# A change to a kernel

A Trainium2 kernel in raw Bass. Each change is traced through the code before it is run; then its result is given, and at the end why.

## The inputs

From the reference program:

~~~python
kernel_name = 'mk_vit_tower_d1_tok_img256_r4_f80869'
~~~

The reference program's inputs, by name, type and shape:

~~~text
x: float32 [16, 1, 224, 224]
L0_tok_W: float32 [64, 64]
L0_tok_b: float32 [64]
L0_attn_W_ih: float32 [64, 64]
L0_attn_W_hh: float32 [64, 64]
L0_attn_b_ih: float32 [64]
L0_attn_b_hh: float32 [64]
L0_ffn_gate_w: float32 [64, 16]
L0_ffn_gate_b: float32 [16]
L0_ffn_w1: float32 [16, 64, 128]
L0_ffn_b1: float32 [16, 128]
L0_ffn_w2: float32 [16, 128, 64]
L0_ffn_b2: float32 [16, 64]
L0_ffn_gamma: float32 [64]
L0_ffn_beta: float32 [64]
~~~

## The kernel

This version passes the check below.

~~~python
import concourse.bass as bass
from concourse import mybir
from contextlib import ExitStack
def vit_tower_kernel(nc, x_in, tok_w, tok_b, w_ih, w_hh, b_ih, b_hh, gate_w, gate_b,
                     w1, b1, w2, b2, gamma, beta, out):
    f32 = mybir.dt.float32
    f32r = mybir.dt.float32r
    i32 = mybir.dt.int32
    ALU = mybir.AluOpType
    ACT = mybir.ActivationFunctionType
    X = mybir.AxisListType.X
    D = w_ih.shape[0]
    STEPS = out.shape[0]
    P = out.shape[1]
    TILES = out.shape[2]
    TOK = P * TILES
    HALF = TOK // 2
    E = w1.shape[1]
    Q = E // 2
    F = w1.shape[2]
    K_IN = tok_w.shape[0]
    PAIRS = (TILES + 1) // 2
    EVEN = 2 * PAIRS
    FIRST = P * PAIRS
    REST = TOK - FIRST
    EPS = 1e-5
    FAR = -1.0e30
    RING = 4
    LANES = 3
    PARTS = 2
    assert 2 * D == 128 and F == 128 and FIRST <= 512 and HALF <= 512 and EVEN * D <= 512
    assert Q % RING == 0 and (STEPS - 4) % 2 == 0
    gates_dram = nc.dram_tensor("gates_dram", (STEPS, E, EVEN * P), f32)
    h2_dram = nc.dram_tensor("h2_dram", (STEPS, P, TILES, D), f32)
    ctx = ExitStack()
    with ctx:
        def sb(name, shape, dt=f32):
            return ctx.enter_context(nc.sbuf_tensor(name, shape, dt))
        def ps(name, banks):
            return ctx.enter_context(nc.psum_tensor(name, [128, 512 * banks], f32))
        def sem(name):
            return ctx.enter_context(nc.semaphore(name))
        tokw = sb("tokw", [K_IN + 1, D])
        wih = sb("wih", [2 * D, 2 * D])
        whh = sb("whh", [2 * D, 2 * D])
        rbias = sb("rbias", [2 * D, 2])
        rb = sb("rb", [2 * D, 1])
        w1f = sb("w1f", [2 * D, E, F])
        w1hi = sb("w1hi", [2 * D, E, F], f32r)
        w1lo = sb("w1lo", [2 * D, E, F], f32r)
        gwf = sb("gwf", [2 * D, E])
        gwhl = sb("gwhl", [2 * D, 2 * E], f32r)
        b1c = sb("b1c", [F, E])
        w2s = sb("w2s", [F, E, D])
        b2c = sb("b2c", [2 * D, Q])
        gbias = sb("gbias", [P, E])
        gam = sb("gam", [P, D])
        bet = sb("bet", [P, D])
        ident = sb("ident", [128, 128])
        rank_i = sb("rank_i", [P, E], i32)
        rank = sb("rank", [P, E])
        nhalf = sb("nhalf", [P, TILES])
        total = sb("total", [P, LANES, TILES])
        cen = sb("cen", [P, LANES, TILES, D])
        sq = sb("sq", [P, LANES, TILES, D])
        sumsq = sb("sumsq", [P, LANES, TILES])
        var = sb("var", [P, LANES, TILES])
        inv_std = sb("inv_std", [P, LANES, TILES])
        xcur = sb("xcur", [K_IN + 1, TOK])
        h1 = [sb(f"h1_{i}", [P, TILES, D]) for i in range(2)]
        xn1 = sb("xn1", [P, EVEN, D])
        xn1t = sb("xn1t", [2 * D, FIRST])
        hid = sb("hid", [2 * D, FIRST])
        h2 = sb("h2", [P, TILES, D])
        x2 = sb("x2", [P, TILES, D])
        x2hl = sb("x2hl", [P, TILES, 2, D], f32r)
        xt = [sb(f"xt{i}", [2 * D, TOK], f32r) for i in range(2)]
        lg = sb("lg", [P, TILES, E])
        hit = sb("hit", [P, TILES, E])
        best = [sb(f"best{i}", [P, TILES, E]) for i in range(2)]
        tv = sb("tv", [P, 9, TILES])
        gates = sb("gates", [P, EVEN, E])
        gt = sb("gt", [2 * E, FIRST])
        spread = [sb(f"spread{i}", [2 * D, Q, TOK]) for i in range(2)]
        hexp = [sb(f"hexp{i}", [F, TOK]) for i in range(RING)]
        prod = [sb(f"prod{i}", [2 * D, TOK]) for i in range(RING)]
        acc = [sb(f"acc{i}", [2 * D, TOK]) for i in range(2)]
        y = sb("y", [P, TILES, D])
        h2c = sb("h2c", [P, TILES, D])
        h2b = sb("h2b", [P, TILES, D])
        yn = sb("yn", [P, TILES, D])
        yo = sb("yo", [P, TILES, D])
        pZ = [ps(f"pZ{i}", 2) for i in range(2)]
        pO = ps("pO", 2)
        pA = ps("pA", 1)
        pB = ps("pB", 1)
        class Chain:
            def __init__(self, name, stages):
                self.sem, self.stages = sem(name), stages.split()
            def wait(self, eng, step, stage):
                eng.wait_ge(self.sem, step * len(self.stages) + self.stages.index(stage) + 1)
        EMBED = Chain("embed_stage", "h1 sum center rstd norm turned xn1t")
        MIX = Chain("mix_stage", "pre hid hid_turned h2 sum center rstd x2 hi lo turned_a turned_b xt_a xt_b")
        GATE = Chain("gate_stage", "logits hi_part biased max1 hit1 ranked1 first1 best1 without "
                                   "max2 hit2 ranked2 first2 best2 diff exp den p1 p2 g1 g2 gates turned gt")
        CLOSE = Chain("close_stage", "turned y_even y sum center rstd norm gamma out")
        NORM = Chain("norm_stage", "square sumsq var")
        FILL = 3
        embed_loaded = sem("embed_weights_loaded")
        cell_loaded = sem("cell_and_gate_weights_loaded")
        experts_loaded = sem("expert_weights_loaded")
        xload = sem("x_loaded")
        consts = sem("constants_set")
        rb_set = sem("rb_set")
        rank_set = sem("rank_set")
        gw_split = sem("gate_w_split")
        w1_split = sem("w1_split")
        h1_kept = sem("h1_kept")
        h2_stored = sem("h2_stored")
        h2_loaded = sem("h2_loaded")
        h2b_set = sem("h2b_set")
        gt_stored = sem("gates_stored")
        spread_in = [sem(f"spread_loaded_{i}") for i in range(PARTS)]
        z_ready = sem("z_ready")
        h_ready = sem("h_ready")
        y_ready = sem("y_ready")
        p_ready = sem("product_ready")
        summed = sem("product_summed")
        stored = sem("out_stored")
        def halves(tensor):
            return tensor[:, :].rearrange("p (b c) -> p b c", b=2)[:, :, 0:HALF]
        def tiles_of(bank):
            return bank[0:P, 0:TILES * D].rearrange("p (i d) -> p i d", d=D)
        def lanes_of(embed=False, mix=False, close=False):
            return slice(0 if embed else 1 if mix else 2, 3 if close else 2 if mix else 1)
        def over_d(ap):
            return ap.unsqueeze(2).to_broadcast([P, TILES, D])
        def over_e(ap):
            return ap.unsqueeze(2).to_broadcast([P, TILES, E])
        def over_tiles(ap, n):
            return ap.unsqueeze(1).to_broadcast([P, TILES, n])
        def known(value, bound):
            return isinstance(value, int) and value < bound
        def run(eng, body):
            body(-2, 0, mix=True, embed=True)
            body(-1, 1, gate=True, mix=True, embed=True)
            body(0, 0, experts=True, gate=True, mix=True, embed=True)
            with eng.Fori(0, (STEPS - 4) // 2) as i:
                t = 2 * i + 1
                body(t, 1, experts=True, gate=True, mix=True, embed=True, close=True)
                body(t + 1, 0, experts=True, gate=True, mix=True, embed=True, close=True)
            body(STEPS - 3, 1, experts=True, gate=True, mix=True, close=True)
            body(STEPS - 2, 0, experts=True, gate=True, close=True)
            body(STEPS - 1, 1, experts=True, close=True)
        block = ctx.enter_context(nc.Block())
        embed_loads = [(tokw[0:K_IN, :], tok_w), (tokw[K_IN:K_IN + 1, :], tok_b.unsqueeze(0))]
        cell_loads, expert_loads = [], []
        for k in range(2):
            rows = slice(k * D, (k + 1) * D)
            cell_loads += [(wih[rows, rows], w_ih), (whh[rows, rows], w_hh),
                           (rbias[rows, 0:1], b_ih.unsqueeze(1)), (rbias[rows, 1:2], b_hh.unsqueeze(1)),
                           (gwf[rows, :], gate_w)]
            expert_loads += [(w1f[rows, :, :], w1)]
        cell_loads += [(gbias[:, :], gate_b.partition_broadcast(P))]
        expert_loads += [(b1c[:, :], b1), (w2s[:, :, :], w2), (b2c[:, :], b2),
                         (gam[:, :], gamma.partition_broadcast(P)), (bet[:, :], beta.partition_broadcast(P))]
        CELL_LOADED = 16 * len(cell_loads)
        EXPERTS_LOADED = 16 * len(expert_loads)
        fills = [(xcur[K_IN:K_IN + 1, :], 1.0), (wih[:, :], 0.0), (whh[:, :], 0.0), (ident[:, :], 0.0),
                 (xn1[:, :, :], 0.0), (nhalf[:, :], -0.5), (hid[:, :], 0.0), (gates[:, :, :], 0.0)]
        ONES_SET, ZEROS_SET, RANK_SET, IDENT_SET = 1, 3, len(fills) + 1, len(fills) + 2
        @block.sync
        def _(sp):
            def load_x(s):
                if not known(s, 1):
                    EMBED.wait(sp, s - 1, "h1")
                sp.dma_start(xcur[0:K_IN, :], x_in[:, bass.ds(s * TOK, TOK)]).then_inc(xload, 16)
            def keep_h2(s):
                MIX.wait(sp, s, "h2")
                sp.dma_start(h2_dram[bass.ds(s, 1), :, :, :].rearrange("s p i d -> (s p) i d"),
                             h2[:, :, :]).then_inc(h2_stored, 16)
            def fetch_h2(s):
                sp.wait_ge(h2_stored, 16 * s + 16)
                if not known(s, 1):
                    sp.wait_ge(h2b_set, s)
                sp.dma_start(h2c[:, :, :], h2_dram[bass.ds(s, 1), :, :, :].rearrange("s p i d -> (s p) i d"))\
                    .then_inc(h2_loaded, 16)
            def spread_gates(s, par):
                GATE.wait(sp, s, "gt")
                rows = gates_dram[bass.ds(s, 1), :, :].rearrange("s e (i c) -> (s e) i c", i=PAIRS)
                for k in range(2):
                    n = TILES // 2 + 1 - k
                    sp.dma_start(rows[:, 0:n, k * P:(k + 1) * P],
                                 gt[k * E:(k + 1) * E, 0:n * P].rearrange("e (i p) -> e i p", p=P))\
                        .then_inc(gt_stored, 16)
                sp.wait_ge(gt_stored, 32 * s + 32)
                if not known(s, 2):
                    sp.wait_ge(p_ready, (s - 1) * 2 * Q)
                for part in range(PARTS):
                    for k in range(2):
                        q0, n = part * (Q // PARTS), Q // PARTS
                        src = gates_dram[bass.ds(s, 1), :, 0:TOK].rearrange("s (q k) n -> k s q n", k=2)[k]
                        sp.dma_start(spread[par][k * D:(k + 1) * D, q0:q0 + n, :],
                                     src[:, q0:q0 + n, :].to_broadcast([D, n, TOK])).then_inc(spread_in[part], 16)
            def store(s):
                CLOSE.wait(sp, s, "out")
                sp.dma_start(out[bass.ds(s, 1), :, :, :].rearrange("s p i d -> (s p) i d"), yo[:, :, :])\
                    .then_inc(stored, 16)
            def body(t, par, experts=False, gate=False, mix=False, embed=False, close=False):
                if embed:
                    load_x(t + 3)
                if known(t, -1):
                    for dst, src in expert_loads:
                        sp.dma_start(dst, src).then_inc(experts_loaded, 16)
                if close:
                    fetch_h2(t - 1)
                if mix:
                    keep_h2(t + 2)
                if gate:
                    spread_gates(t + 1, 1 - par)
                if close:
                    store(t - 1)
            load_x(0)
            for dst, src in embed_loads:
                sp.dma_start(dst, src).then_inc(embed_loaded, 16)
            sp.wait_ge(consts, ZEROS_SET)
            for dst, src in cell_loads:
                sp.dma_start(dst, src).then_inc(cell_loaded, 16)
            run(sp, body)
            fetch_h2(STEPS - 1)
            store(STEPS - 1)
            sp.wait_ge(stored, 16 * STEPS)
        @block.gpsimd
        def _(pool):
            for k, (dst, value) in enumerate(fills):
                if k:
                    pool.wait_ge(consts, k)
                nc.gpsimd.memset(dst, value).then_inc(consts, 1)
            pool.wait_ge(consts, len(fills))
            nc.gpsimd.iota(rank_i[:, :], pattern=[[-1, E]], base=E, channel_multiplier=0).then_inc(consts, 1)
            pool.wait_ge(consts, RANK_SET)
            nc.gpsimd.affine_select(out=ident[:, :], in_=ident[:, :], compare_op=ALU.not_equal, fill=1.0,
                                    base=0, pattern=[[-1, 128]], channel_multiplier=1).then_inc(consts, 1)
            def rstd(chain, n, lane):
                NORM.wait(pool, n, "var")
                nc.gpsimd.tensor_tensor(inv_std[:, lane, :], var[:, lane, :], nhalf[:, :], ALU.pow)\
                    .then_inc(chain.sem, 1)
            def add(step, q, par):
                n = step * Q + q
                pool.wait_ge(p_ready, 2 * n + 2)
                if q == 0:
                    MIX.wait(pool, step, "xt_b")
                    sofar = xt[par][:, :].bitcast(f32)
                else:
                    pool.wait_ge(summed, n)
                    sofar = acc[par][:, :]
                nc.gpsimd.tensor_tensor(acc[par][:, :], sofar, prod[q % RING][:, :], ALU.add).then_inc(summed, 1)
            def add_beta(s):
                pool.wait_ge(experts_loaded, EXPERTS_LOADED)
                pool.wait_ge(h2_loaded, 16 * s + 16)
                if not known(s, 1):
                    CLOSE.wait(pool, s - 1, "out")
                nc.gpsimd.tensor_tensor(h2b[:, :, :], h2c[:, :, :], over_tiles(bet[:, :], D), ALU.add)\
                    .then_inc(h2b_set, 1)
            def body(t, par, experts=False, gate=False, mix=False, embed=False, close=False):
                for u in range(E):
                    if experts and u % 2 == 1:
                        if u > 1:
                            add(t, u // 2 - 1, par)
                        elif not known(t, 1):
                            add(t - 1, Q - 1, 1 - par)
                    if close and u == 2:
                        add_beta(t - 1)
                    if embed and u == 11:
                        rstd(EMBED, t + FILL, 0)
                    if mix and u == 12:
                        rstd(MIX, t + FILL, 1)
                    if close and u == 13:
                        rstd(CLOSE, t + FILL, 2)
            rstd(EMBED, 0, 0)
            run(pool, body)
            add(STEPS - 1, Q - 1, (STEPS - 1) % 2)
            add_beta(STEPS - 1)
            rstd(CLOSE, STEPS + FILL, 2)
        @block.scalar
        def _(act):
            def keep_h1(s, par):
                EMBED.wait(act, s, "h1")
                if not known(s, 2):
                    MIX.wait(act, s - 2, "h2")
                nc.scalar.activation(h1[par][:, :, :], tiles_of(pB), ACT.Copy).then_inc(h1_kept, 1)
            def keep_xt(s, par):
                MIX.wait(act, s, "turned_b")
                if not known(s, 2):
                    act.wait_ge(summed, (s - 2) * Q + 1)
                nc.scalar.activation(xt[par][:, 0:FIRST], pA[:, 0:FIRST], ACT.Copy).then_inc(MIX.sem, 1)
                nc.scalar.activation(xt[par][:, FIRST:TOK], pB[:, 0:REST], ACT.Copy).then_inc(MIX.sem, 1)
            def square(lanes):
                nc.scalar.activation(sq[:, lanes, :, :], cen[:, lanes, :, :], ACT.Square).then_inc(NORM.sem, 1)
            def keep_xn1t(s):
                EMBED.wait(act, s, "turned")
                if not known(s, 1):
                    MIX.wait(act, s - 1, "pre")
                nc.scalar.activation(xn1t[:, :], pB[:, 0:FIRST], ACT.Copy).then_inc(EMBED.sem, 1)
            def body(t, par, experts=False, gate=False, mix=False, embed=False, close=False):
                for u in range(E):
                    if experts:
                        n = t * E + u
                        act.wait_ge(z_ready, n + 1)
                        if not known(n, RING):
                            act.wait_ge(y_ready, t * E + 2 * (u // 2) - RING + 2)
                        nc.scalar.activation(hexp[u % RING][:, :].rearrange("p (b c) -> p b c", b=2),
                                             halves(pZ[u % 2]), ACT.Relu, bias=b1c[:, u:u + 1])\
                            .then_inc(h_ready, 1)
                    if gate and u == 1:
                        keep_xt(t + 1, 1 - par)
                    if embed and u == 5:
                        keep_h1(t + 3, 1 - par)
                    if mix and u == 2:
                        MIX.wait(act, t + 2, "pre")
                        nc.scalar.activation(hid[:, :], pA[:, 0:FIRST], ACT.Tanh, bias=rb[:, 0:1])\
                            .then_inc(MIX.sem, 1)
                    if gate and u == 6:
                        GATE.wait(act, t + 1, "diff")
                        nc.scalar.activation(tv[:, 5, :], tv[:, 4, :], ACT.Exp).then_inc(GATE.sem, 1)
                    if gate and u == 10:
                        GATE.wait(act, t + 1, "turned")
                        if not known(t, 0):
                            act.wait_ge(gt_stored, 32 * t + 32)
                        nc.scalar.activation(gt[:, :], pB[0:2 * E, 0:FIRST], ACT.Copy).then_inc(GATE.sem, 1)
                    if u == 11 and (mix or close):
                        if embed:
                            EMBED.wait(act, t + 3, "center")
                        if mix:
                            MIX.wait(act, t + 2, "center")
                        if close:
                            CLOSE.wait(act, t - 1, "center")
                        square(lanes_of(embed, mix, close))
                    if known(t, 0) and gate and u == 12:
                        act.wait_ge(experts_loaded, EXPERTS_LOADED)
                        nc.scalar.activation(w1hi[:, :, :], w1f[:, :, :], ACT.Copy).then_inc(w1_split, 1)
                    if embed and u == 15:
                        keep_xn1t(t + 3)
                    if mix and u == 15:
                        MIX.wait(act, t + 2, "x2")
                        nc.scalar.activation(x2hl[:, :, 0, :], x2[:, :, :], ACT.Copy).then_inc(MIX.sem, 1)
            keep_h1(0, 0)
            EMBED.wait(act, 0, "center")
            square(lanes_of(embed=True))
            keep_xn1t(0)
            act.wait_ge(cell_loaded, CELL_LOADED)
            nc.scalar.activation(gwhl[:, 0:E], gwf[:, :], ACT.Copy).then_inc(gw_split, 1)
            act.wait_ge(rb_set, 1)
            run(act, body)
            CLOSE.wait(act, STEPS - 1, "center")
            square(lanes_of(close=True))
        @block.vector
        def _(dve):
            def norm_sum(chain, s, lane, src):
                nc.vector.tensor_reduce(total[:, lane, :], src, X, ALU.add).then_inc(chain.sem, 1)
            def norm_center(chain, s, lane, src):
                chain.wait(dve, s, "sum")
                nc.vector.scalar_tensor_tensor(out=cen[:, lane, :, :], in0=over_d(total[:, lane, :]), scalar=-1.0 / D,
                                               in1=src, op0=ALU.mult, op1=ALU.add).then_inc(chain.sem, 1)
            def norm_var(n, lanes):
                NORM.wait(dve, n, "square")
                nc.vector.tensor_reduce(sumsq[:, lanes, :], sq[:, lanes, :, :], X, ALU.add).then_inc(NORM.sem, 1)
                NORM.wait(dve, n, "sumsq")
                nc.vector.tensor_scalar(var[:, lanes, :], sumsq[:, lanes, :], 1.0 / D, EPS, ALU.mult, ALU.add)\
                    .then_inc(NORM.sem, 1)
            def norm_scale(chain, s, lane, dst):
                chain.wait(dve, s, "rstd")
                nc.vector.tensor_tensor(dst, cen[:, lane, :, :], over_d(inv_std[:, lane, :]), ALU.mult)\
                    .then_inc(chain.sem, 1)
            def embed_sum(s, par):
                dve.wait_ge(h1_kept, s + 1)
                norm_sum(EMBED, s, 0, h1[par][:, :, :])
            def close_add(s):
                CLOSE.wait(dve, s, "turned")
                for bank, first, end in ((pA, 0, PAIRS), (pB, PAIRS, TILES)):
                    parts = bank[0:P, 0:(end - first) * 2 * D].rearrange("p (i k d) -> p i d k", k=2, d=D)
                    nc.vector.tensor_reduce(y[:, first:end, :], parts, X, ALU.add).then_inc(CLOSE.sem, 1)
            def close_sum(s):
                CLOSE.wait(dve, s, "y")
                norm_sum(CLOSE, s, 2, y[:, :, :])
            def bias_logits(s):
                GATE.wait(dve, s, "logits")
                parts = pB[0:P, 0:TILES * 2 * E].rearrange("p (i k e) -> p k i e", e=E, k=2)
                nc.vector.tensor_tensor(lg[:, :, :], parts[:, 0, :, :], over_tiles(gbias[:, :], E), ALU.add)\
                    .then_inc(GATE.sem, 1)
                GATE.wait(dve, s, "hi_part")
                nc.vector.tensor_tensor(lg[:, :, :], parts[:, 1, :, :], lg[:, :, :], ALU.add).then_inc(GATE.sem, 1)
            def find(s, k):
                top, mark, one = tv[:, k, :], tv[:, 2 + k, :], best[k]
                GATE.wait(dve, s, "without" if k else "biased")
                nc.vector.tensor_reduce(top, lg[:, :, :], X, ALU.max).then_inc(GATE.sem, 1)
                GATE.wait(dve, s, f"max{k + 1}")
                nc.vector.tensor_tensor(hit[:, :, :], lg[:, :, :], over_e(top), ALU.is_equal).then_inc(GATE.sem, 1)
                GATE.wait(dve, s, f"hit{k + 1}")
                nc.vector.tensor_tensor(hit[:, :, :], hit[:, :, :], over_tiles(rank[:, :], E), ALU.mult)\
                    .then_inc(GATE.sem, 1)
                GATE.wait(dve, s, f"ranked{k + 1}")
                nc.vector.tensor_reduce(mark, hit[:, :, :], X, ALU.max).then_inc(GATE.sem, 1)
                GATE.wait(dve, s, f"first{k + 1}")
                nc.vector.tensor_tensor(one[:, :, :], hit[:, :, :], over_e(mark), ALU.is_equal).then_inc(GATE.sem, 1)
            def find_first(s):
                find(s, 0)
                GATE.wait(dve, s, "best1")
                nc.vector.scalar_tensor_tensor(out=lg[:, :, :], in0=best[0][:, :, :], scalar=FAR, in1=lg[:, :, :],
                                               op0=ALU.mult, op1=ALU.add).then_inc(GATE.sem, 1)
            def find_second(s):
                find(s, 1)
                nc.vector.tensor_tensor(tv[:, 4, :], tv[:, 1, :], tv[:, 0, :], ALU.subtract).then_inc(GATE.sem, 1)
            def gate_weights(s):
                GATE.wait(dve, s, "exp")
                nc.vector.tensor_scalar(tv[:, 6, :], tv[:, 5, :], 1.0, None, ALU.add).then_inc(GATE.sem, 1)
                GATE.wait(dve, s, "den")
                nc.vector.reciprocal(tv[:, 7, :], tv[:, 6, :]).then_inc(GATE.sem, 1)
                GATE.wait(dve, s, "p1")
                nc.vector.tensor_tensor(tv[:, 8, :], tv[:, 5, :], tv[:, 7, :], ALU.mult).then_inc(GATE.sem, 1)
                GATE.wait(dve, s, "p2")
                nc.vector.tensor_tensor(best[0][:, :, :], best[0][:, :, :], over_e(tv[:, 7, :]), ALU.mult)\
                    .then_inc(GATE.sem, 1)
                nc.vector.tensor_tensor(best[1][:, :, :], best[1][:, :, :], over_e(tv[:, 8, :]), ALU.mult)\
                    .then_inc(GATE.sem, 1)
                GATE.wait(dve, s, "g2")
                nc.vector.tensor_tensor(gates[:, 0:TILES, :], best[0][:, :, :], best[1][:, :, :], ALU.add)\
                    .then_inc(GATE.sem, 1)
            def product(step, q, par):
                n = step * Q + q
                if q % (Q // PARTS) == 0:
                    dve.wait_ge(spread_in[q // (Q // PARTS)], (step + 1) * 2 * 16)
                if not known(n, RING):
                    dve.wait_ge(summed, n - RING + 1)
                for b in range(2):
                    dve.wait_ge(y_ready, 2 * n + b + 1)
                    nc.vector.scalar_tensor_tensor(
                        out=prod[q % RING][:, b * HALF:(b + 1) * HALF], in0=halves(pO)[:, b, :],
                        scalar=b2c[:, q:q + 1], in1=spread[par][:, q, b * HALF:(b + 1) * HALF],
                        op0=ALU.add, op1=ALU.mult).then_inc(p_ready, 1)
            def close_gamma(s):
                CLOSE.wait(dve, s, "norm")
                nc.vector.tensor_tensor(yn[:, :, :], yn[:, :, :], over_tiles(gam[:, :], D), ALU.mult)\
                    .then_inc(CLOSE.sem, 1)
            def close_out(s):
                CLOSE.wait(dve, s, "gamma")
                dve.wait_ge(h2b_set, s + 1)
                if not known(s, 1):
                    dve.wait_ge(stored, 16 * s)
                nc.vector.tensor_tensor(yo[:, :, :], yn[:, :, :], h2b[:, :, :], ALU.add).then_inc(CLOSE.sem, 1)
            def body(t, par, experts=False, gate=False, mix=False, embed=False, close=False):
                g, s, a, c = t + 1, t + 2, t + 3, t - 1
                for u in range(E):
                    if experts and u % 2 == 1:
                        if u > 1:
                            product(t, u // 2 - 1, par)
                        elif not known(t, 1):
                            product(t - 1, Q - 1, 1 - par)
                    if gate and u == 3:
                        bias_logits(g)
                        find_first(g)
                    if mix and u == 5:
                        MIX.wait(dve, s, "hid_turned")
                        dve.wait_ge(h1_kept, s + 1)
                        if not known(s, 1):
                            dve.wait_ge(h2_stored, 16 * s)
                        nc.vector.tensor_tensor(h2[:, :, :], tiles_of(pA), h1[par][:, :, :], ALU.add)\
                            .then_inc(MIX.sem, 1)
                    if gate and u == 5:
                        find_second(g)
                    if gate and u == 7:
                        gate_weights(g)
                    if close and u == 7:
                        close_add(c)
                    if mix and u == 5:
                        MIX.wait(dve, s, "h2")
                        norm_sum(MIX, s, 1, h2[:, :, :])
                    if embed and u == 7:
                        embed_sum(a, 1 - par)
                    if close and u == 9:
                        close_sum(c)
                    if mix and u == 9:
                        norm_center(MIX, s, 1, h2[:, :, :])
                    if embed and u == 9:
                        norm_center(EMBED, a, 0, h1[1 - par][:, :, :])
                    if close and u == 9:
                        norm_center(CLOSE, c, 2, y[:, :, :])
                    if u == 11 and (mix or close):
                        norm_var(t + FILL, lanes_of(embed, mix, close))
                    if known(t, 0) and gate and u == 13:
                        dve.wait_ge(w1_split, 1)
                        nc.vector.tensor_tensor(w1lo[:, :, :], w1f[:, :, :], w1hi[:, :, :].bitcast(f32), ALU.subtract)\
                            .then_inc(w1_split, 1)
                    if embed and u == 13:
                        norm_scale(EMBED, a, 0, xn1[:, 0:TILES, :])
                    if mix and u == 13:
                        norm_scale(MIX, s, 1, x2[:, :, :])
                    if mix and u == 15:
                        MIX.wait(dve, s, "hi")
                        nc.vector.tensor_tensor(x2hl[:, :, 1, :], x2[:, :, :], x2hl[:, :, 0, :].bitcast(f32),
                                                ALU.subtract).then_inc(MIX.sem, 1)
                    if close and u == 15:
                        norm_scale(CLOSE, c, 2, yn[:, :, :])
                        close_gamma(c)
                        close_out(c)
            embed_sum(0, 0)
            norm_center(EMBED, 0, 0, h1[0][:, :, :])
            norm_var(0, lanes_of(embed=True))
            dve.wait_ge(cell_loaded, CELL_LOADED)
            nc.vector.tensor_tensor(rb[:, :], rbias[:, 0:1], rbias[:, 1:2], ALU.add).then_inc(rb_set, 1)
            norm_scale(EMBED, 0, 0, xn1[:, 0:TILES, :])
            dve.wait_ge(gw_split, 1)
            nc.vector.tensor_tensor(gwhl[:, E:2 * E], gwf[:, :], gwhl[:, 0:E].bitcast(f32), ALU.subtract)\
                .then_inc(gw_split, 1)
            dve.wait_ge(consts, RANK_SET)
            nc.vector.tensor_copy(rank[:, :], rank_i[:, :]).then_inc(rank_set, 1)
            dve.wait_ge(rank_set, 1)
            run(dve, body)
            last = STEPS - 1
            product(last, Q - 1, last % 2)
            close_add(last)
            close_sum(last)
            norm_center(CLOSE, last, 2, y[:, :, :])
            norm_var(STEPS + FILL, lanes_of(close=True))
            norm_scale(CLOSE, last, 2, yn[:, :, :])
            close_gamma(last)
            close_out(last)
        @block.tensor
        def _(pe):
            pe.wait_ge(embed_loaded, 16 * len(embed_loads))
            pe.wait_ge(consts, ONES_SET)
            def embed_in(s):
                pe.wait_ge(xload, 16 * s + 16)
                if not known(s, 2):
                    GATE.wait(pe, s - 2, "biased")
                elif not known(s, 1):
                    EMBED.wait(pe, s - 1, "xn1t")
                for i in range(TILES):
                    last = nc.tensor.matmul(tiles_of(pB)[:, i, :], xcur[:, i * P:(i + 1) * P], tokw[:, :],
                                            start=True, stop=True)
                last.then_inc(EMBED.sem, 1)
            def embed_turn(s):
                EMBED.wait(pe, s, "norm")
                if not known(s, 2):
                    GATE.wait(pe, s - 2, "gt")
                for i in range(PAIRS):
                    last = nc.tensor.transpose(pB[:, i * P:(i + 1) * P],
                                               xn1[:, 2 * i:2 * i + 2, :].rearrange("p a d -> p (a d)"),
                                               ident[0:P, 0:P])
                last.then_inc(EMBED.sem, 1)
            def recur(s):
                EMBED.wait(pe, s, "xn1t")
                if not known(s, 1):
                    MIX.wait(pe, s - 1, "xt_b")
                nc.tensor.matmul(pA[:, 0:FIRST], wih[:, :], xn1t[:, :], start=True, stop=False)
                nc.tensor.matmul(pA[:, 0:FIRST], whh[:, :], hid[:, :], start=False, stop=True).then_inc(MIX.sem, 1)
            def hidden_turn(s):
                MIX.wait(pe, s, "hid")
                for i in range(PAIRS):
                    last = nc.tensor.transpose(pA[0:P, i * 2 * D:(i + 1) * 2 * D], hid[:, i * P:(i + 1) * P],
                                               ident[:, :])
                last.then_inc(MIX.sem, 1)
            def x2_turn(s, mix):
                MIX.wait(pe, s, "lo")
                if mix:
                    EMBED.wait(pe, s + 1, "xn1t")
                for bank, first, end in ((pA, 0, PAIRS), (pB, PAIRS, TILES)):
                    for i in range(first, end):
                        last = nc.tensor.transpose(bank[:, (i - first) * P:(i - first + 1) * P],
                                                   x2hl[:, i, :, :].bitcast(f32).rearrange("p a d -> p (a d)"),
                                                   ident[0:P, 0:P])
                    last.then_inc(MIX.sem, 1)
            def logits(s, par):
                MIX.wait(pe, s, "xt_b")
                if known(s, 1):
                    pe.wait_ge(gw_split, 2)
                for i in range(TILES):
                    last = nc.tensor.matmul(pB[0:P, i * 2 * E:(i + 1) * 2 * E], xt[par][:, i * P:(i + 1) * P],
                                            gwhl[:, :], start=True, stop=True)
                last.then_inc(GATE.sem, 1)
            def gates_turn(s, embed, close):
                GATE.wait(pe, s, "gates")
                if close:
                    CLOSE.wait(pe, s - 2, "y")
                elif embed:
                    pe.wait_ge(h1_kept, s + 3)
                for i in range(PAIRS):
                    last = nc.tensor.transpose(pB[0:2 * E, i * P:(i + 1) * P],
                                               gates[:, 2 * i:2 * i + 2, :].rearrange("p a e -> p (a e)"),
                                               ident[0:P, 0:P])
                last.then_inc(GATE.sem, 1)
            def first_layer(t, e, par):
                n = t * E + e
                if e == 0:
                    MIX.wait(pe, t, "xt_b")
                if known(n, 1):
                    pe.wait_ge(w1_split, 2)
                if not known(n, 2):
                    pe.wait_ge(h_ready, n - 1)
                for b in range(2):
                    for k, w in enumerate((w1hi, w1lo)):
                        last = nc.tensor.matmul(halves(pZ[e % 2])[:, b, :], w[:, e, :],
                                                xt[par][:, b * HALF:(b + 1) * HALF], start=(k == 0), stop=(k == 1))
                last.then_inc(z_ready, 1)
            def second_layer(t, q):
                n = t * Q + q
                pe.wait_ge(h_ready, 2 * n + 2)
                for b in range(2):
                    if not known(n, 1):
                        pe.wait_ge(p_ready, 2 * n - 1 + b)
                    for k in range(2):
                        e = 2 * q + k
                        last = nc.tensor.matmul(halves(pO)[k * D:(k + 1) * D, b, :], w2s[:, e, :],
                                                hexp[e % RING][:, b * HALF:(b + 1) * HALF], start=True, stop=True)
                    last.then_inc(y_ready, 1)
            def sum_turn(s, par, gate=False, mix=False, embed=False):
                pe.wait_ge(summed, s * Q + Q)
                if mix:
                    MIX.wait(pe, s + 3, "h2")
                if embed:
                    pe.wait_ge(h1_kept, s + 5)
                elif gate:
                    GATE.wait(pe, s + 2, "biased")
                for bank, first, end in ((pA, 0, PAIRS), (pB, PAIRS, TILES)):
                    for i in range(first, end):
                        last = nc.tensor.transpose(bank[0:P, (i - first) * 2 * D:(i - first + 1) * 2 * D],
                                                   acc[par][:, i * P:(i + 1) * P], ident[:, :])
                last.then_inc(CLOSE.sem, 1)
            def body(t, par, experts=False, gate=False, mix=False, embed=False, close=False):
                for u in range(E):
                    if experts:
                        first_layer(t, u, par)
                    if mix and u == 2:
                        recur(t + 2)
                    if gate and u == 3:
                        logits(t + 1, 1 - par)
                    if mix and u == 4:
                        hidden_turn(t + 2)
                    if embed and u == 5:
                        embed_in(t + 3)
                    if close and u == 7:
                        sum_turn(t - 1, 1 - par, gate, mix, embed)
                    if gate and u == 10:
                        gates_turn(t + 1, embed, close)
                    if experts and u % 2 == 1:
                        if u > 1:
                            second_layer(t, u // 2 - 1)
                        elif not known(t, 1):
                            second_layer(t - 1, Q - 1)
                    if gate and u == 1:
                        x2_turn(t + 1, mix)
                    if embed and u == 15:
                        embed_turn(t + 3)
            embed_in(0)
            pe.wait_ge(consts, IDENT_SET)
            embed_turn(0)
            pe.wait_ge(cell_loaded, CELL_LOADED)
            run(pe, body)
            second_layer(STEPS - 1, Q - 1)
            sum_turn(STEPS - 1, (STEPS - 1) % 2)
def kernel(**inputs):
    import numpy as np
    import concourse.bacc as bacc
    from concourse import mybir as mb
    from concourse.bass_utils import run_bass_kernel_spmd
    steps, _, height, width = inputs["x"].shape
    patch = 8
    rows, cols = height // patch, width // patch
    d = inputs["L0_tok_W"].shape[0]
    tiles = 7
    p = rows * cols // tiles
    def a(name):
        return np.asarray(inputs["L0_" + name])
    x = np.asarray(inputs["x"]).reshape(steps, rows, patch, cols, patch).transpose(2, 4, 0, 1, 3)
    x = x.reshape(patch * patch, steps, p, tiles).transpose(0, 1, 3, 2).reshape(patch * patch, -1)
    arrays = {
        "x_in": x, "tok_w": a("tok_W").T, "tok_b": a("tok_b"), "w_ih": a("attn_W_ih").T, "w_hh": a("attn_W_hh").T,
        "b_ih": a("attn_b_ih"), "b_hh": a("attn_b_hh"), "gate_w": a("ffn_gate_w"), "gate_b": a("ffn_gate_b"),
        "w1": a("ffn_w1").transpose(1, 0, 2), "b1": a("ffn_b1").T, "w2": a("ffn_w2").transpose(1, 0, 2),
        "b2": a("ffn_b2").reshape(-1, 2, d).transpose(1, 2, 0).reshape(2 * d, -1), "gamma": a("ffn_gamma"), "beta": a("ffn_beta"),
    }
    arrays = {k: np.ascontiguousarray(v) for k, v in arrays.items()}
    nc = bacc.Bacc("TRN2", target_bir_lowering=False, num_devices=1)
    args = [nc.dram_tensor(k, v.shape, mb.dt.from_np(v.dtype), kind="ExternalInput").ap() for k, v in arrays.items()]
    out = nc.dram_tensor("out", (steps, p, tiles, d), mb.dt.float32, kind="ExternalOutput").ap()
    vit_tower_kernel(nc, *args, out)
    r = run_bass_kernel_spmd(nc, [arrays], core_ids=[0])
    return r.results[0]["out"].reshape(steps, rows * cols, d)
~~~

## The check

Each version is built for the chip and then run in the instruction-level simulator with its race detector on. The run must end, and the outputs must be finite and agree with the reference within bounds. A version can fail by a data race, a semaphore race, a deadlock, NaN or inf, wrong values, a read of memory that it has not written, or a refusal by the build. The simulator fills memory that was never written with NaN and refuses most reads of bytes that still belong to an earlier tile.

## Change 1, to the kernel above

~~~diff
--- before.py
+++ after.py
@@ -41,8 +41,7 @@
         def sem(name):
             return ctx.enter_context(nc.semaphore(name))
         tokw = sb("tokw", [K_IN + 1, D])
-        wih = sb("wih", [2 * D, 2 * D])
-        whh = sb("whh", [2 * D, 2 * D])
+        cell = sb("cell", [2 * D, 2, D])
         rbias = sb("rbias", [2 * D, 2])
         rb = sb("rb", [2 * D, 1])
         w1f = sb("w1f", [2 * D, E, F])
@@ -68,9 +67,8 @@
         inv_std = sb("inv_std", [P, LANES, TILES])
         xcur = sb("xcur", [K_IN + 1, TOK])
         h1 = [sb(f"h1_{i}", [P, TILES, D]) for i in range(2)]
-        xn1 = sb("xn1", [P, EVEN, D])
-        xn1t = sb("xn1t", [2 * D, FIRST])
-        hid = sb("hid", [2 * D, FIRST])
+        xn1 = sb("xn1", [P, TILES, D])
+        state = sb("state", [2 * D, 2, FIRST])
         h2 = sb("h2", [P, TILES, D])
         x2 = sb("x2", [P, TILES, D])
         x2hl = sb("x2hl", [P, TILES, 2, D], f32r)
@@ -99,8 +97,8 @@
                 self.sem, self.stages = sem(name), stages.split()
             def wait(self, eng, step, stage):
                 eng.wait_ge(self.sem, step * len(self.stages) + self.stages.index(stage) + 1)
-        EMBED = Chain("embed_stage", "h1 sum center rstd norm turned xn1t")
-        MIX = Chain("mix_stage", "pre hid hid_turned h2 sum center rstd x2 hi lo turned_a turned_b xt_a xt_b")
+        EMBED = Chain("embed_stage", "h1 sum center rstd norm turned xn1t_odd xn1t")
+        MIX = Chain("mix_stage", "pre hid_odd hid hid_turned h2_even h2 sum center rstd x2 hi lo turned_a turned_b xt_a xt_b")
         GATE = Chain("gate_stage", "logits hi_part biased max1 hit1 ranked1 first1 best1 without "
                                    "max2 hit2 ranked2 first2 best2 diff exp den p1 p2 g1 g2 gates turned gt")
         CLOSE = Chain("close_stage", "turned y_even y sum center rstd norm gamma out")
@@ -157,7 +155,7 @@
         cell_loads, expert_loads = [], []
         for k in range(2):
             rows = slice(k * D, (k + 1) * D)
-            cell_loads += [(wih[rows, rows], w_ih), (whh[rows, rows], w_hh),
+            cell_loads += [(cell[rows, k, :], w_ih), (cell[rows, 1 - k, :], w_hh),
                            (rbias[rows, 0:1], b_ih.unsqueeze(1)), (rbias[rows, 1:2], b_hh.unsqueeze(1)),
                            (gwf[rows, :], gate_w)]
             expert_loads += [(w1f[rows, :, :], w1)]
@@ -166,9 +164,9 @@
                          (gam[:, :], gamma.partition_broadcast(P)), (bet[:, :], beta.partition_broadcast(P))]
         CELL_LOADED = 16 * len(cell_loads)
         EXPERTS_LOADED = 16 * len(expert_loads)
-        fills = [(xcur[K_IN:K_IN + 1, :], 1.0), (wih[:, :], 0.0), (whh[:, :], 0.0), (ident[:, :], 0.0),
-                 (xn1[:, :, :], 0.0), (nhalf[:, :], -0.5), (hid[:, :], 0.0), (gates[:, :, :], 0.0)]
-        ONES_SET, ZEROS_SET, RANK_SET, IDENT_SET = 1, 3, len(fills) + 1, len(fills) + 2
+        fills = [(xcur[K_IN:K_IN + 1, :], 1.0), (ident[:, :], 0.0), (nhalf[:, :], -0.5), (state[:, :, :], 0.0),
+                 (gates[:, :, :], 0.0)]
+        ONES_SET, STATE_SET, RANK_SET, IDENT_SET = 1, 4, len(fills) + 1, len(fills) + 2
         @block.sync
         def _(sp):
             def load_x(s):
@@ -223,7 +221,6 @@
             load_x(0)
             for dst, src in embed_loads:
                 sp.dma_start(dst, src).then_inc(embed_loaded, 16)
-            sp.wait_ge(consts, ZEROS_SET)
             for dst, src in cell_loads:
                 sp.dma_start(dst, src).then_inc(cell_loaded, 16)
             run(sp, body)
@@ -301,7 +298,16 @@
                 EMBED.wait(act, s, "turned")
                 if not known(s, 1):
                     MIX.wait(act, s - 1, "pre")
-                nc.scalar.activation(xn1t[:, :], pB[:, 0:FIRST], ACT.Copy).then_inc(EMBED.sem, 1)
+                if known(s, 1):
+                    act.wait_ge(consts, STATE_SET)
+                nc.scalar.activation(state[D:2 * D, 1, 0:REST], pB[D:2 * D, 0:REST], ACT.Copy).then_inc(EMBED.sem, 1)
+                nc.scalar.activation(state[0:D, 0, :], pB[0:D, 0:FIRST], ACT.Copy).then_inc(EMBED.sem, 1)
+            def new_hidden(s):
+                MIX.wait(act, s, "pre")
+                nc.scalar.activation(state[0:D, 1, 0:REST], pA[0:D, 0:REST], ACT.Tanh, bias=rb[0:D, 0:1])\
+                    .then_inc(MIX.sem, 1)
+                nc.scalar.activation(state[D:2 * D, 0, :], pA[D:2 * D, 0:FIRST], ACT.Tanh, bias=rb[D:2 * D, 0:1])\
+                    .then_inc(MIX.sem, 1)
             def body(t, par, experts=False, gate=False, mix=False, embed=False, close=False):
                 for u in range(E):
                     if experts:
@@ -317,9 +323,10 @@
                     if embed and u == 5:
                         keep_h1(t + 3, 1 - par)
                     if mix and u == 2:
-                        MIX.wait(act, t + 2, "pre")
-                        nc.scalar.activation(hid[:, :], pA[:, 0:FIRST], ACT.Tanh, bias=rb[:, 0:1])\
-                            .then_inc(MIX.sem, 1)
+                        new_hidden(t + 2)
+                    if known(t, 0) and gate and u == 5:
+                        act.wait_ge(experts_loaded, EXPERTS_LOADED)
+                        nc.scalar.activation(w1hi[:, :, :], w1f[:, :, :], ACT.Copy).then_inc(w1_split, 1)
                     if gate and u == 6:
                         GATE.wait(act, t + 1, "diff")
                         nc.scalar.activation(tv[:, 5, :], tv[:, 4, :], ACT.Exp).then_inc(GATE.sem, 1)
@@ -336,9 +343,6 @@
                         if close:
                             CLOSE.wait(act, t - 1, "center")
                         square(lanes_of(embed, mix, close))
-                    if known(t, 0) and gate and u == 12:
-                        act.wait_ge(experts_loaded, EXPERTS_LOADED)
-                        nc.scalar.activation(w1hi[:, :, :], w1f[:, :, :], ACT.Copy).then_inc(w1_split, 1)
                     if embed and u == 15:
                         keep_xn1t(t + 3)
                     if mix and u == 15:
@@ -464,8 +468,11 @@
                         dve.wait_ge(h1_kept, s + 1)
                         if not known(s, 1):
                             dve.wait_ge(h2_stored, 16 * s)
-                        nc.vector.tensor_tensor(h2[:, :, :], tiles_of(pA), h1[par][:, :, :], ALU.add)\
-                            .then_inc(MIX.sem, 1)
+                        for odd, n in ((0, PAIRS), (1, TILES // 2)):
+                            column = 0 if odd else (TILES // 2 + 1) * D
+                            hidden = pA[0:P, column:column + n * D].rearrange("p (i d) -> p i d", d=D)
+                            nc.vector.tensor_tensor(h2[:, odd::2, :], hidden, h1[par][:, odd::2, :], ALU.add)\
+                                .then_inc(MIX.sem, 1)
                     if gate and u == 5:
                         find_second(g)
                     if gate and u == 7:
@@ -487,7 +494,7 @@
                         norm_center(CLOSE, c, 2, y[:, :, :])
                     if u == 11 and (mix or close):
                         norm_var(t + FILL, lanes_of(embed, mix, close))
-                    if known(t, 0) and gate and u == 13:
+                    if known(t, 0) and gate and u == 11:
                         dve.wait_ge(w1_split, 1)
                         nc.vector.tensor_tensor(w1lo[:, :, :], w1f[:, :, :], w1hi[:, :, :].bitcast(f32), ALU.subtract)\
                             .then_inc(w1_split, 1)
@@ -544,21 +551,24 @@
                 if not known(s, 2):
                     GATE.wait(pe, s - 2, "gt")
                 for i in range(PAIRS):
-                    last = nc.tensor.transpose(pB[:, i * P:(i + 1) * P],
-                                               xn1[:, 2 * i:2 * i + 2, :].rearrange("p a d -> p (a d)"),
+                    n = min(2, TILES - 2 * i)
+                    last = nc.tensor.transpose(pB[0:n * D, i * P:(i + 1) * P],
+                                               xn1[:, 2 * i:2 * i + n, :].rearrange("p a d -> p (a d)"),
                                                ident[0:P, 0:P])
                 last.then_inc(EMBED.sem, 1)
             def recur(s):
                 EMBED.wait(pe, s, "xn1t")
                 if not known(s, 1):
                     MIX.wait(pe, s - 1, "xt_b")
-                nc.tensor.matmul(pA[:, 0:FIRST], wih[:, :], xn1t[:, :], start=True, stop=False)
-                nc.tensor.matmul(pA[:, 0:FIRST], whh[:, :], hid[:, :], start=False, stop=True).then_inc(MIX.sem, 1)
+                nc.tensor.matmul(pA[D:2 * D, 0:FIRST], cell[:, 0, :], state[:, 0, :], start=True, stop=True)
+                nc.tensor.matmul(pA[0:D, 0:REST], cell[:, 1, :], state[:, 1, 0:REST], start=True, stop=True)\
+                    .then_inc(MIX.sem, 1)
             def hidden_turn(s):
                 MIX.wait(pe, s, "hid")
-                for i in range(PAIRS):
-                    last = nc.tensor.transpose(pA[0:P, i * 2 * D:(i + 1) * 2 * D], hid[:, i * P:(i + 1) * P],
-                                               ident[:, :])
+                for i in [*range(1, TILES, 2), *reversed(range(0, TILES, 2))]:
+                    column = (i // 2 if i % 2 else TILES // 2 + i // 2) * D
+                    last = nc.tensor.transpose(pA[0:P, column:column + 2 * D],
+                                               state[:, 1 if i % 2 else 0, (i // 2) * P:(i // 2 + 1) * P], ident[:, :])
                 last.then_inc(MIX.sem, 1)
             def x2_turn(s, mix):
                 MIX.wait(pe, s, "lo")
~~~

### Trace

1. Hunks in order.
- `wih`, `whh` become `cell` [2D, 2, D].
- `xn1` shrinks to TILES; `xn1t` and `hid` become `state` [2D, 2, FIRST].
- EMBED gains `xn1t_odd`; MIX gains `hid_odd` and `h2_even`.
- `cell_loads` fills `cell`; `fills` drops to five; `STATE_SET` replaces `ZEROS_SET`, and sync's wait goes.
- `keep_xn1t` becomes two ACT copies; `new_hidden` is two Tanhs on pA.
- The `w1hi` copy moves from u 12 to 5, `w1lo` from u 13 to 11.
- The h2 add is split in two on DVE.
- `embed_turn` handles a one-tile last pair in pB; `recur` becomes two K=128 matmuls in pA; `hidden_turn` becomes seven overlapping transposes in pA.

2. Numbers. TILES = 7, so PAIRS = 4 and EVEN = 8. `2 * D == 128` gives D = 64. The u indices reach 15, consistent with E = 16. P is at most 128 by `FIRST <= 512`; FIRST = 4P, REST = 3P.

3. Does `cell` match `state`? For k=0, `cell[0:64,0]` is w_ih and `cell[0:64,1]` is w_hh. For k=1, `cell[64:128,1]` is w_ih and `cell[64:128,0]` is w_hh. State slot 0 holds normalised even tiles in rows 0:64 and even hidden in rows 64:128. Slot 1 holds odd hidden in rows 0:64 and normalised odd tiles in rows 64:128. Both products are therefore W_ih x + W_hh h. The four loads cover every byte of `cell`, so no zero fill is needed and removing `sp.wait_ge(consts, ZEROS_SET)` exposes nothing. The list still has 11 entries, and the PE waits `CELL_LOADED` before `run`.

4. Are the constants numbered correctly? The fills count xcur 1, ident 2, nhalf 3, state 4, gates 5; iota makes 6 and affine_select 7. `STATE_SET` = 4, `RANK_SET` = 6 and `IDENT_SET` = 7 agree. ACT waits for 4 before its first write of `state`. Recur(0) waits EMBED `xn1t` of step 0, hence sees zeroed hidden rows. DVE waits 6 before `run`, so the gates fill precedes its writes. `xn1` has no fill, but `norm_scale` writes all seven tiles before `embed_turn`.

5. Do the chains count? EMBED has 8 stages: h1, sum, center, rstd, norm, turned each once, then two ACT copies. MIX has 16: pre 1, Tanh 2, turned 1, h2 2, sum, center, rstd, x2, hi, lo 6, then 2 and 2. The total agrees. The new first-of-pair stages are awaited by nobody; every consumer names `hid`, `h2` or `xn1t`, the later increment of the same engine.

6. `embed_turn`: pairs 0 to 2 give 128 rows in columns 0:3P; pair 3 has n = 1 and writes only rows 0:64 of 3P:4P. `keep_xn1t` reads `pB[D:2*D, 0:REST]` and `pB[0:D, 0:FIRST]`, exactly what was written. Start partition 64 matches on input and output. Later pB work is held: `x2_turn` waits EMBED `xn1t` of s+1, and `embed_in(1)` waits `xn1t` of step 0.

7. `recur`: outputs are `pA[64:128, 0:FIRST]` and `pA[0:64, 0:REST]`. Two start flags fall in one bank, but the PSUM page of the Trainium skill limits the clearing to the written 32-partition quadrants, and these are disjoint; neither accumulates further. Column tile 64 with a 64-column stationary operand is legal, the output's start partition giving the tile. The increment sits on the second matmul; the tensor engine page says matmuls end in program order, so `pre` covers both. `new_hidden` reads precisely the written areas, with bias rows 0:64 and 64:128 of `rb`; `rbias` is loaded for both halves.

8. `hidden_turn` reads all 128 rows, so each transpose emits 128 columns, half of them unwanted. By hand:
- i=1 goes to 0:128, hidden at 0:64.
- i=3 goes to 64:192, hidden at 64:128.
- i=5 goes to 128:256, hidden at 128:192, junk at 192:256.
- i=6 goes to 384:512, junk at 384:448, hidden at 448:512.
- i=4 goes to 320:448, hidden at 384:448.
- i=2 goes to 256:384, hidden at 320:384.
- i=0 goes to 192:320, junk at 192:256, hidden at 256:320.

No junk lands on a hidden block already written. Could an overlap add instead of overwrite? In the passing kernel transposes land on columns whose bits `recur` has set, and the result was correct, so they overwrite. Column 512 ends the bank exactly.

9. DVE: for even tiles `column` = 4*64 = 256, n = 4, reading 256:512 as tiles 0, 2, 4, 6. For odd tiles column 0, n = 3, reading tiles 1, 3, 5. `h2[:, odd::2, :]` has 4 and 3 tiles; the shapes agree. One PSUM input each. The two writes are disjoint, and `norm_sum` waits `h2`.

10. New hazard: `hidden_turn(s-1)` now reads the x rows of `state`, while `keep_xn1t(s)` waits, besides EMBED `turned` of s, only `MIX.wait(act, s - 1, "pre")`. Can ACT overwrite x rows under the transpose? With s = t+3, ACT at u 11 has executed `MIX.wait(act, t + 2, "center")`, and center follows h2, which follows `hid_turned` of t+2. Every body with embed also has mix, starting at t = -2. So the copy at u 15 is ordered after the transpose in every trip. The in-order wait on ACT's queue closes the race.

11. Hidden rows: `new_hidden(s)` waits `pre(s)`, which comes on the PE after `hidden_turn(s-1)`. `hidden_turn(s)` waits `hid`, the second Tanh, before overwriting pA; ACT is a strict FIFO and both increments are needed. Next pA users wait `h2` (`sum_turn`) or `lo` (`x2_turn`).

12. The moved splits occur only at t = -1. ACT at u 5 waits on expert loads that sync issues in body(-2), after `load_x(1)`, needing only EMBED h1(0). DVE at u 11 follows `norm_var`, whose square is after ACT's u 5; `w1_split` is then already on its way. No cycle. `first_layer` at n=0 still waits 2.

13. Names: `wih`, `whh`, `hid`, `xn1t` and `ZEROS_SET` have no surviving reader. SBUF use falls.

14. Weighing: no fault was met. The riskiest access is the wide read in `hidden_turn` against `keep_xn1t`, closed by the `center` wait at u 11. A residual risk is the builder's treatment of the stepped slice `odd::2`. The forecast is a pass.

Verdict before the run: it passes the check (chance of passing: 88 in 100).

### Result

The version passed the check.

## Why change 1 passed

A near version failed with a data race:

~~~text
PsumBankConflict: PSUM bank conflict (core 0): PE WRITE(pA) and the earlier PE WRITE(pA) both use PSUM bank 6, partitions 0-31, and nothing orders them: the earlier instruction is PE instruction #15 and engine PE is only synchronized with PE instructions through #13. PSUM collision: two Tensor Engine matmuls from different row tiles (stationary operands at SBUF partitions 64 and 0, tiling mode 64x128) write the same PSUM bank quadrant (partitions 0-111 and 0-111) without ordering. The PE array runs different row tiles of one tiling mode concurrently; on trn2 this is NRT error 1004 (PSUM_COLLISION) at 4 or more fp32 columns per matmul and silently wrong sums at 1-2 columns.
[cut]
~~~

From that version to this one (the hunks that bear on the fault; one other is left out):

~~~diff
--- before.py
+++ after.py
@@ -469,6 +469,9 @@
                         if not known(s, 1):
                             dve.wait_ge(h2_stored, 16 * s)
-                        nc.vector.tensor_tensor(h2[:, :, :], tiles_of(pA), h1[par][:, :, :], ALU.add)\
-                            .then_inc(MIX.sem, 1)
+                        for odd, n in ((0, PAIRS), (1, TILES // 2)):
+                            column = 0 if odd else (TILES // 2 + 1) * D
+                            hidden = pA[0:P, column:column + n * D].rearrange("p (i d) -> p i d", d=D)
+                            nc.vector.tensor_tensor(h2[:, odd::2, :], hidden, h1[par][:, odd::2, :], ALU.add)\
+                                .then_inc(MIX.sem, 1)
                     if gate and u == 5:
                         find_second(g)
@@ -563,10 +566,8 @@
             def hidden_turn(s):
                 MIX.wait(pe, s, "hid")
-                last_tile = slice((TILES // 2) * P, (TILES // 2 + 1) * P)
-                nc.tensor.transpose(pA[0:P, (TILES - 2) * D:TILES * D], state[:, 0, last_tile], ident[:, :])
-                for i in range(TILES - 1):
-                    rows = slice(0, D) if i % 2 else slice(D, 2 * D)
-                    last = nc.tensor.transpose(tiles_of(pA)[:, i, :], state[rows, i % 2, (i // 2) * P:(i // 2 + 1) * P],
-                                               ident[rows, rows])
+                for i in [*range(1, TILES, 2), *reversed(range(0, TILES, 2))]:
+                    column = (i // 2 if i % 2 else TILES // 2 + i // 2) * D
+                    last = nc.tensor.transpose(pA[0:P, column:column + 2 * D],
+                                               state[:, 1 if i % 2 else 0, (i // 2) * P:(i // 2 + 1) * P], ident[:, :])
                 last.then_inc(MIX.sem, 1)
             def x2_turn(s, mix):
~~~

The likeliest break was `hidden_turn`, which writes seven transposes into bank pA with nothing ordering them but the PE queue. After one full-height transpose of the last tile, the near version transposed only the hidden half of the other six tiles: `rows = slice(0, D) if i % 2 else slice(D, 2 * D)`, so operands alternated between SBUF partitions 64 and 0. These are different row tiles, and the message reports two such writes to pA, bank 6, "64x128" tiling, unordered. Which two transposes is not named; likely two neighbouring ones in the `range(TILES - 1)` loop.

This version reads `state[:, 1 if i % 2 else 0, ...]` with the whole `ident[:, :]`: all 128 partitions, so no second row tile exists. The rule is on the PSUM page of the Trainium skill (different row tiles may not access one bank at the same time) and in the message.

The price is a junk half beside every hidden block. The order `[*range(1, TILES, 2), *reversed(range(0, TILES, 2))]` makes each later write cover only junk or free columns: hidden ends at 0:192 (odd tiles) and 256:512 (even tiles), junk at 192:256. The h2 adds skip it with `column = 0 if odd else (TILES // 2 + 1) * D`.

The trace in hindsight. The forecast was right. Step 8 decided the data layout, and its seven column ranges recount correctly; step 10 rightly closed the new overwrite hazard through the `center` wait. There is a gap: step 8 notes that `hidden_turn` "reads all 128 rows" but never says that this keeps the transposes in one row tile, the very point on which the near version failed. Step 8's "so they overwrite" rests on the earlier kernel's pass, since the flags inside `nc.tensor.transpose` are not printed. The pass settles, for the simulator, that overlap and the doubt about `odd::2`; no chip run of either is shown.

To carry over. When a change makes matmuls or transposes read part of the partitions, check whether operands starting at different row tiles write one PSUM bank without a wait between them; where full-height reads avoid this, check that the write order leaves no junk on the results.
